# A change to a kernel

A Trainium2 kernel in raw Bass. Each change is traced through the code before it is run; then its result is given, and at the end why.

## The inputs

From the reference program:

~~~python
kernel_name = 'mk_xattn_seq_d4_seqx_r4_14c2b4'
~~~

The reference program's inputs, by name, type and shape:

~~~text
x: float32 [8, 256, 512]
ctx_2048: float32 [8, 256, 512]
mask_BxS2_ik0: int32 [8, 256]
L0_xattn_ln1_w: float32 [512]
L0_xattn_ln1_b: float32 [512]
L0_xattn_ln2_w: float32 [512]
L0_xattn_ln2_b: float32 [512]
L0_xattn_maa_x: float32 [512]
L0_xattn_maa_w1: float32 [512, 160]
L0_xattn_maa_w2: float32 [5, 32, 512]
L0_xattn_maa_stack: float32 [1, 5, 512]
L0_xattn_time_decay: float32 [512]
L0_xattn_td_w1: float32 [512, 64]
L0_xattn_td_w2: float32 [64, 512]
L0_xattn_u: float32 [32, 16, 1]
L0_xattn_Wr: float32 [512, 512]
L0_xattn_Wk: float32 [512, 512]
L0_xattn_Wv: float32 [512, 512]
L0_xattn_Wg: float32 [512, 512]
L0_xattn_Wo: float32 [512, 512]
L0_xattn_gn_w: float32 [512]
L0_xattn_gn_b: float32 [512]
L0_xattn_ffn_maa_k: float32 [512]
L0_xattn_ffn_maa_r: float32 [512]
L0_xattn_Wfk: float32 [512, 512]
L0_xattn_Wfr: float32 [512, 512]
L0_xattn_Wfv: float32 [512, 512]
L1_xattn_q_w: float32 [512, 512]
L1_xattn_q_b: float32 [512]
L1_xattn_kv_w: float32 [512, 1024]
L1_xattn_kv_b: float32 [1024]
L1_xattn_out_w: float32 [512, 512]
L1_xattn_out_b: float32 [512]
L1_xattn_postnorm_w: float32 [512]
L1_xattn_mlp_w1: float32 [512, 2048]
L1_xattn_mlp_b1: float32 [2048]
L1_xattn_mlp_w2: float32 [2048, 512]
L1_xattn_mlp_b2: float32 [512]
L2_xattn_ln1_w: float32 [512]
L2_xattn_ln1_b: float32 [512]
L2_xattn_ln2_w: float32 [512]
L2_xattn_ln2_b: float32 [512]
L2_xattn_maa_x: float32 [512]
L2_xattn_maa_w1: float32 [512, 160]
L2_xattn_maa_w2: float32 [5, 32, 512]
L2_xattn_maa_stack: float32 [5, 512]
L2_xattn_time_decay: float32 [512]
L2_xattn_decay_w1: float32 [512, 64]
L2_xattn_decay_w2: float32 [64, 512]
L2_xattn_faaaa: float32 [32, 16]
L2_xattn_Wr: float32 [512, 512]
L2_xattn_Wk: float32 [512, 512]
L2_xattn_Wv: float32 [512, 512]
L2_xattn_Wg: float32 [512, 512]
L2_xattn_Wo: float32 [512, 512]
L2_xattn_gn_w: float32 [512]
L2_xattn_gn_b: float32 [512]
L2_xattn_ffn_maa_k: float32 [512]
L2_xattn_ffn_maa_r: float32 [512]
L2_xattn_ffn_Wk: float32 [512, 512]
L2_xattn_ffn_Wr: float32 [512, 512]
L2_xattn_ffn_Wv: float32 [512, 512]
L3_xattn_w_q: float32 [512, 512]
L3_xattn_w_k: float32 [512, 512]
L3_xattn_w_v: float32 [512, 512]
L3_xattn_w_o: float32 [512, 512]
L3_xattn_alpha: float32 []
~~~

## The kernel

This version passes the check below. Parts that the changes do not touch are left out, as marked.

~~~python
import numpy as np
from contextlib import ExitStack
import concourse.bass as bass
from concourse import mybir
F32 = mybir.dt.float32
F32R = mybir.dt.float32r
I32 = mybir.dt.int32
ALU = mybir.AluOpType
ACT = mybir.ActivationFunctionType
AX = mybir.AxisListType.X
P = 128
E = 512
NC = E // P
B = 8
T = 256
TT = T // P
S = 16
HT = P // S
DM = 32
# ... lines 20 to 24 left out
NPAR = 16
# ... lines 26 to 30 left out
MIXES = {A_XK: (0, 0, F_XT), A_XW: (1, 1, F_W1), A_XR: (3, 2, A_PK), A_XG: (4, 3, A_PD1), A_XV: (2, 4, A_PR)}
# ... lines 32 to 36 left out
def up_to(n, per, k):
    return n * per + k
def wait(eng, sem, value):
    if not (isinstance(value, int) and value <= 0):
        eng.wait_ge(sem, value)
def wait_apart(eng, s, sem, value):
    eng.wait_ge(sem, value)
    eng.nop().then_inc(s["parted"], 1)
# ... lines 45 to 48 left out
        tt = t if u is None else u * 2 + t
        self.first_t, self.t, self.parity = t, tt, t % 2
        self.wkv, self.behind = 0 <= t < B, in_step(t, C_OT)
        self.ahead, self.first = in_step(t, A_XK), in_step(t, F_XT)
# ... lines 53 to 55 left out
        made = [sum(in_step(i, j) for i in range(-2, t) for j in range(p, NJ, 2)) + B * layer * NJ // 2
                for p in range(2)]
# ... lines 58 to 61 left out
    def fills_before(self, j):
        return self.fills[j % 2] + sum(in_step(self.first_t, i) for i in range(j % 2, j, 2))
# ... lines 64 to 73 left out
def rwkv_layer(nc, layer, k, sems, w, x_src, x_dst):
    ident, stT, s0, selr, red, head8 = k["ident"], k["stT"], k["s0"], k["selr"], k["red"], k["head8"]
    tag = f"r{layer}_"
    with ExitStack() as ctx:
        def sb(name, shape, dt=F32):
            return ctx.enter_context(nc.sbuf_tensor(tag + name, shape, dt))
        wr, wk, wv, wg, wo = (sb(n, [P, NC, E]) for n in ("wr", "wk", "wv", "wg", "wo"))
        wfk, wfr, wfv = (sb(n, [P, NC, E]) for n in ("wfk", "wfr", "wfv"))
        w1 = sb("w1", [P, NC, 5 * DM])
        w2 = sb("w2", [P, E])
# ... lines 84 to 86 left out
        par = sb("par", [P, NPAR, NC])
        decay = [sb(f"decay{i}", [P, NC, T + 1]) for i in range(2)]
        kT = [sb(f"kT{i}", [P, NC, T]) for i in range(2)]
# ... lines 90 to 105 left out
        small = sb("small", [P, 384])
# ... lines 107 to 114 left out
        nhalf = k["nhalf"]
# ... lines 116 to 122 left out
        xs = x_src.rearrange("b (s p) e -> b p s e", p=P)
        xd = x_dst.rearrange("b (s p) e -> b p s e", p=P)
# ... lines 125 to 129 left out
        with nc.Block() as block:
# ... lines 131 to 159 left out
                def free(st, j):
                    wait(pe, s[f"free{j % 2}"], st.fills_before(j))
                    return job_of(st, j)
                def transposes_cm(dst, src):
                    for c in range(NC):
                        for tt in range(TT):
                            m = pe.transpose(dst[:, c, tt * P:(tt + 1) * P], src[:, tt, c * P:(c + 1) * P], ident[:, :])
                    return m
# ... lines 168 to 172 left out
                def product_cm(dst, wt, x):
                    for o in range(NC):
                        for c in range(NC):
                            m = pe.matmul(dst[:, o, :], wt[:, c, o * P:(o + 1) * P], x[:, c, :],
                                          start=(c == 0), stop=(c == NC - 1))
                    return m
                def product_tm(dst, wt, x):
                    for tt in range(TT):
                        for c in range(NC):
                            m = pe.matmul(dst[:, tt, :], x[:, c, tt * P:(tt + 1) * P], wt[:, c, :],
                                          start=(c == 0), stop=(c == NC - 1))
                    return m
# ... lines 185 to 286 left out
            def _(act):
                act.wait_ge(s["weights"], up_to(layer, 16 * 14, 16 * 14))
                act.wait_ge(s["zeros"], up_to(layer, 7, 7))
                def dense(st, j):
                    dt_, dc = job_of(st, j)
                    q = st.parity
                    def made():
                        act.wait_ge(s["dense"], st.job(j))
# ... lines 295 to 305 left out
                    elif j in (C_XT, F_XT):
# ... lines 307 to 311 left out
                        for c in range(NC):
                            m = act.activation(dst[:, c, 1:T + 1], dc[:, c, :], ACT.Identity,
                                               bias=par[:, lb, c:c + 1], scale=par[:, lw, c:c + 1])
# ... lines 315 to 372 left out
                def read_o(st, c):
                    act.wait_ge(s["reduced"], up_to(st.nb, NG, 4 * c + 4))
                    if st.behind and c == 0:
                        act.wait_ge(s["hvar"], up_to(st.nc, 1, 1))
                    act.activation(oP[:, c, :], O[c % 2][:, 0:T], ACT.Copy).then_inc(s["o_read"], 1)
                def body(st):
# ... lines 379 to 396 left out
                pipeline(act, layer, body)
            @block.gpsimd
            def _(pool):
                pool.memset(w2g[:, :], 0.0).then_inc(s["zeros"], 1)
                pool.memset(td2[:, :], 0.0).then_inc(s["zeros"], 1)
                pool.memset(th[:, :, :], 0.0).then_inc(s["zeros"], 1)
                pool.memset(thg[:, :], 0.0).then_inc(s["zeros"], 1)
                pool.memset(td[:, :], 0.0).then_inc(s["zeros"], 1)
                pool.memset(decay[0][:, :, 0:1], 0.0).then_inc(s["zeros"], 1)
                pool.memset(decay[1][:, :, 0:1], 0.0).then_inc(s["zeros"], 1)
# ... lines 407 to 413 stand in the diff
                        _, mv, vare, rstd = norms["2"]
                        wait_apart(pool, s, s["moments2"], up_to(st.nc, 2, 2))
                        inverse_root(s["rstd2"], mv[:, :, 1], vare, rstd, st.nc, 1.0)
                    elif j in MIXES:
                        turn = MIXES[j][1]
                        pool.wait_ge(s["shift_mixed"], up_to(st.na, 20, 4 * turn + 4))
                        m = cm((m0, m1)[turn % 2])
                        pool.tensor_tensor(m, m, ext[:, :, 1:T + 1], ALU.add).then_inc(s["mixed"], 1)
# ... lines 422 to 425 left out
                def scale_heads(st):
                    pool.wait_ge(s["hrs"], up_to(st.nc, ROOT_STEPS, ROOT_STEPS))
                    v = c1[:, :].rearrange("p (h j) -> p h j", j=S)
                    pool.tensor_tensor(v, v, hrs.unsqueeze(2).broadcast_to([P, TT * NC * HT, S]),
                                       ALU.mult).then_inc(s["gn_scaled"], 1)
                def wkv(st, g):
                    if g in ON_POOL:
                        c = g // 4
                        pool.wait_ge(s["scanned"], up_to(st.nb, NG, g + 1))
                        pool.tensor_tensor(state[g % 2][:, :, :], state[g % 2][:, :, :],
                                           rT[st.parity][:, c:c + 1, :].broadcast_to([P, 4, T]),
                                           ALU.mult).then_inc(s["rs_pool"], 1)
                def body(st):
                    for g in range(NG):
                        if st.wkv:
                            wkv(st, g)
                        if st.first and C_FK in SLOTS[g]:
                            _, mv, vare, rstd = norms["1"]
# ... lines 444 to 462 left out
            def _(dve):
                dve.wait_ge(s["weights"], up_to(layer, 16 * 14, 16 * 14))
                def moments(x, n, which):
                    stats, mv, _, rstd = norms[which]
# ... lines 467 to 471 left out
                def normalise(x, out, n, which):
                    stats, mv, _, rstd = norms[which]
# ... lines 474 to 500 left out
                    def made():
                        dve.wait_ge(s["dense"], st.job(j))
# ... lines 503 to 608 left out
                def body(st):
# ... lines 610 to 632 left out
                    if st.ahead:
                        dve.wait_ge(s[f"free{A_VT % 2}"], st.read(A_VT))
# ... lines 635 to 644 left out
    return up_to(st.nb, len(mine), mine.index(g) + 1)
NH = 16
DH = 32
KEYS = 2 * T
KT = KEYS // P
F = 2048
NF = F // P
# ... lines 652 to 659 stand in the diff
        def sb(name, shape, dt=F32):
            return ctx.enter_context(nc.sbuf_tensor("l_" + name, shape, dt))
        wq, wk, wv, wo = (sb(n, [P, NC, E]) for n in ("wq", "wk", "wv", "wo"))
        w1 = sb("w1", [P, NC, F])
        w2 = sb("w2", [P, NF, E])
        par = sb("par", [P, 4 * NC + NF])
        out_b = sb("out_b", [P, E])
        b2 = sb("b2", [P, E])
# ... lines 668 to 734 stand in the diff
                    def done(m):
                        m.then_inc(s["l_dense"], 1)
                    def transposes_cm(dst, src):
                        for c in range(NC):
                            for tt in range(TT):
# ... lines 740 to 786 stand in the diff
                            pe.matmul(V[tt][:, :], qz[:, c, hh, tt * P:(tt + 1) * P], kT[:, c, :],
                                      start=True, stop=True).then_inc(s["l_scores"], 1)
                    def turn(h):
                        pe.wait_ge(s["l_exp"], up_to(n, TT * NH, TT * (h + 1)))
                        _, dc = free(L_P + h)
                        for kt in range(KT):
                            for tt in range(TT):
                                m = pe.transpose(dc[:, kt, tt * P:(tt + 1) * P],
                                                 probs[h % 2][tt][:, kt * P:(kt + 1) * P], ident[:, :])
# ... lines 796 to 803 stand in the diff
                            pe.wait_ge(s["l_o_read"], up_to(n, NC, c - 1))
                        for kt in range(KT):
                            for hh in range(4):
                                h = 4 * c + hh
# ... lines 808 to 880 stand in the diff
                        _, dc = made(L_P + h)
                        if h >= 8:
                            act.wait_ge(s["l_values"], up_to(n, NC, h // 4 - 1))
                        done(act.activation(ring[:, h % 8, :, :], dc, ACT.Copy), L_P + h)
# ... lines 885 to 944 stand in the diff
                        dve.wait_ge(s["l_dense"], made_value(n, j))
# ... lines 946 to 1006 stand in the diff
    scale = float(E) ** -0.5
    with ExitStack() as ctx:
        def sb(name, shape, dt=F32):
            return ctx.enter_context(nc.sbuf_tensor("x_" + name, shape, dt))
        wq, wk, wv, wo = (sb(n, [P, NC, E]) for n in ("wq", "wk", "wv", "wo"))
        wkq = sb("wkq", [P, NC, E])
        wvo = sb("wvo", [P, NC, E])
        alpha = sb("alpha", [P, 1])
        ctok = sb("ctok", [P, TT, E])
        xtok = sb("xtok", [P, TT, E])
        cT = sb("cT", [P, NC, T])
        xT = sb("xT", [P, NC, T])
        kT = sb("kT", [P, NC, T])
        v = sb("v", [P, TT, E])
        probs = sb("probs", [P, TT, T])
        pT = sb("pT", [P, TT, T])
        y = sb("y", [P, TT, E])
        small = sb("small", [P, 32])
        top, neg, total, inv, gain = (small[:, 4 * i:4 * i + TT] for i in range(5))
        D = k["D"]
        dcm = [d[:, :, :].rearrange("p b (c t) -> p (b c) t", t=T) for d in D]
        cs = ctx_dram.rearrange("b (s p) e -> b p s e", p=P)
        xs = x_src.rearrange("b (s p) e -> b p s e", p=P)
        yd = out.rearrange("b (s p) e -> b p s e", p=P)
        def made_value(n, j):
            return up_to(n, 7, j + 1 + 4)
        def fills_before(n, j):
            return up_to(n, 4 - j % 2, j // 2 + 2)
        def batch_end(eng, n):
            eng.nop().then_inc(s["x_batch_done"], 1)
            wait_apart(eng, s, s["x_batch_done"], up_to(n, 4, 4))
        with nc.Block() as block:
# ... lines 1039 to 1051 left out
            def _(pe):
# ... lines 1053 to 1065 left out
                def batch(n):
                    def free(j):
                        pe.wait_ge(s[f"x_free{j % 2}"], fills_before(n, j))
                        return D[j % 2], dcm[j % 2]
                    def evacuated(j):
                        pe.wait_ge(s[f"x_free{j % 2}"], fills_before(n, j) + 1)
                    def done(m):
                        m.then_inc(s["x_dense"], 1)
# ... lines 1074 to 1119 left out
            def _(act):
# ... lines 1121 to 1125 left out
                def batch(n):
                    def made(j):
                        act.wait_ge(s["x_dense"], made_value(n, j))
                        return D[j % 2], dcm[j % 2]
                    def done(m, j):
                        m.then_inc(s[f"x_free{j % 2}"], 1)
# ... lines 1132 to 1139 left out
                    for tt in range(TT):
                        m = act.activation(probs[:, tt, :], dt_[:, tt, 0:T], ACT.Exp, bias=neg[:, tt:tt + 1],
                                           scale=scale, accum_out=total[:, tt:tt + 1])
# ... lines 1143 to 1150 left out
            def _(dve):
                dve.wait_ge(s["x_weights"], 16 * 5)
                def batch(n):
                    def made(j):
                        dve.wait_ge(s["x_dense"], made_value(n, j))
                        return D[j % 2], dcm[j % 2]
# ... lines 1157 to 1159 left out
                    dve.tensor_reduce(top, dt_[:, :, 0:T], AX, ALU.max).then_inc(s["x_top"], 1)
                    dve.wait_ge(s["x_top"], up_to(n, 1, 1))
                    dve.tensor_scalar(neg, top, -scale, None, ALU.mult).then_inc(s["x_neg"], 1)
                    dve.wait_ge(s["x_free0"], fills_before(n, X_S) + 1)
                    dve.reciprocal(inv, total).then_inc(s["x_inv"], 1)
                    dve.wait_ge(s["x_inv"], up_to(n, 1, 1))
                    dve.tensor_scalar(gain, inv, alpha[:, 0:1], None, ALU.mult).then_inc(s["x_gain"], 1)
# ... lines 1167 to 1169 left out
                    for tt in range(TT):
                        m = dve.scalar_tensor_tensor(out=y[:, tt, :], in0=dt_[:, tt, :], scalar=gain[:, tt:tt + 1],
                                                     in1=xtok[:, tt, :], op0=ALU.mult, op1=ALU.add)
                        m.then_inc(s["x_y"], 1)
                    dve.wait_ge(s["x_y"], up_to(n, 2, 2))
                    dve.nop().then_inc(s["x_free0"], 1)
                with dve.Fori(0, B) as n:
                    batch(n)
                    batch_end(dve, n)
RWKV_SEMS = """weights zeros step_done dense free0 free1 spread kv s0_in wrep scanned rs rs_pool reduced o_read
# ... lines 1180 to 1186 stand in the diff
def four_layers(nc, t, out):
    scratch = [nc.dram_tensor(f"x_after_{i}", [B, T, E], F32, kind="Internal").ap() for i in range(3)]
    with ExitStack() as ctx:
        def sb(name, shape, dt=F32):
            return ctx.enter_context(nc.sbuf_tensor(name, shape, dt))
        s = {n: ctx.enter_context(nc.semaphore("s_" + n)) for n in ["constants", "rounded", "parted"] + RWKV_SEMS + LATENT_SEMS + CROSS_SEMS}
# ... lines 1193 to 1199 stand in the diff
        )
        with nc.sbuf_tensor("sel", [P, S, P], F32) as sel, nc.Block() as block:
            @block.sync
            def _(sp):
                for dst, name in ((k["ident"], "c_ident"), (sel, "c_sel"), (k["red"], "c_red"), (k["head8"], "c_head8"),
                                  (k["stT"], "state_rows"), (k["s0"], "state_heads")):
                    sp.dma_start(dst[tuple([slice(None)] * len(dst.shape))], t[name]).then_inc(s["constants"], 16)
                sp.wait_ge(s["constants"], 16 * 6)
            @block.vector
            def _(dve):
                dve.memset(k["nhalf"][:, :], -0.5).then_inc(s["rounded"], 1)
# ... lines 1211 to 1271 left out
~~~

## The check

Each version is built for the chip and then run in the instruction-level simulator with its race detector on. The run must end, and the outputs must be finite and agree with the reference within bounds. A version can fail by a data race, a semaphore race, a deadlock, NaN or inf, wrong values, a read of memory that it has not written, or a refusal by the build. The simulator fills memory that was never written with NaN and refuses most reads of bytes that still belong to an earlier tile.

## Change 1, to the kernel above

~~~diff
--- before.py
+++ after.py
@@ -407,7 +407,7 @@
                 def inverse_root(ssem, var, tmp, out, n, scale):
                     pool.tensor_scalar(tmp, var, scale, EPS, ALU.mult, ALU.add).then_inc(ssem, 1)
                     pool.wait_ge(ssem, up_to(n, 2, 1))
-                    pool.tensor_tensor(out, tmp, nhalf[:, 0:tmp.shape[1]], ALU.pow).then_inc(ssem, 1)
+                    pool.tensor_tensor(out, tmp, nhalf[:, :], ALU.pow).then_inc(ssem, 1)
                 def dense(st, j):
                     q = st.parity
                     if j == C_WO:
@@ -652,8 +652,21 @@
 RMS_EPS = 1e-6
 MASKED = -3e38
 QB, KB, VB, PW, B1 = 0, NC, 2 * NC, 3 * NC, 4 * NC
-L_CT, L_XT, L_Q, L_K, L_V, L_P, L_RT, L_RB, L_OUT, L_NT, L_H, L_M2 = 0, 1, 2, 3, 5, 7, 23, 24, 25, 26, 27, 31
-NJ_L = 32
+L_Q, L_KX, L_VX, L_P = 0, 1, 2, 3
+L_CT, L_RT, L_KC, L_RB, L_KC2, L_OUT, L_VC, L_VC2, L_NT, L_XT = range(L_P + NH, L_P + NH + 10)
+L_H = L_XT + 1
+L_M2 = L_H + 4
+NJ_L = L_M2 + 1
+L_NEXT = (L_CT, L_KC, L_KC2, L_VC, L_VC2, L_XT)
+def in_latent(n, j):
+    if not isinstance(n, int):
+        return True
+    return n + 1 < B if j in L_NEXT else n >= 0
+def latent_jobs(n, j, buffers):
+    before = sum(i % 2 in buffers for i in L_NEXT) if not isinstance(n, int) or n >= 0 else 0
+    per = NJ_L // 2 * len(buffers)
+    own = sum(in_latent(n, i) for i in range(j) if i % 2 in buffers)
+    return (n * per if not isinstance(n, int) or n >= 0 else 0) + (before + own)
 def latent_layer(nc, k, s, w, ctx_dram, mask, x_src, x_dst):
     ident, nhalf = k["ident"], k["nhalf"]
     with ExitStack() as ctx:
@@ -668,67 +681,86 @@
         expand = sb("expand", [NH, E])
         ctok = sb("ctok", [P, TT, E])
         xtok = sb("xtok", [P, TT, E])
-        maski = sb("maski", [P, T], I32)
+        xnew = sb("xnew", [P, TT, E])
         maskb = sb("maskb", [P, KEYS])
+        maski = maskb[:, 0:T].bitcast(I32)
         hT = sb("hT", [P, NC, KEYS])
         qz = sb("qz", [P, NC, 4, T])
         kT = sb("kT", [P, NC, KEYS])
         v = sb("v", [P, KT, E])
         probs = [[sb(f"probs{i}{j}", [P, KEYS]) for j in range(TT)] for i in range(2)]
         ring = sb("ring", [P, 8, KT, T])
-        small = sb("small", [P, 256])
-        top = small[:, 0:TT * NH]
-        neg = small[:, 32:32 + TT * NH]
-        total = small[:, 64:64 + TT * NH]
-        inv = small[:, 96:96 + TT * NH]
-        squares = small[:, 128:130]
-        meane = small[:, 132:134]
-        rstd = small[:, 136:138]
-        invT = sb("invT", [NH, T])
+        small = sb("small", [P, 80])
+        top = small[:, 0:2 * TT]
+        neg = small[:, 4:4 + 2 * TT]
+        squares, meane, rstd = (small[:, o:o + TT] for o in (8, 10, 12))
+        total = small[:, 16:16 + TT * NH]
+        inv = small[:, 48:48 + TT * NH]
+        invT = probs[0][0][0:NH, 0:T]
         D, V, O = k["D"], k["V"], k["O"]
         dcm = [d[:, :, :].rearrange("p b (c t) -> p (b c) t", t=T) for d in D]
         hidden = ring[:, 0:4, :, :].rearrange("p a c t -> p (a c) t")
-        xb = ctok
-        aT = hT[:, :, 0:T]
+        cT, xT = hT[:, :, 0:T], hT[:, :, T:KEYS]
+        aT = xT
         attended = ring[:, 4, :, :].rearrange("p c t -> p (c t)").rearrange("p (s e) -> p s e", s=TT)
-        scratch = ring[:, 5, :, :].rearrange("p c t -> p (c t)").rearrange("p (s e) -> p s e", s=TT)
+        xb = scratch = ring[:, 5, :, :].rearrange("p c t -> p (c t)").rearrange("p (s e) -> p s e", s=TT)
         xn = ring[:, 6, :, :].rearrange("p c t -> p (c t)").rearrange("p (s e) -> p s e", s=TT)
         xnT = ring[:, 7, :, :]
         cs = ctx_dram.rearrange("b (s p) e -> b p s e", p=P)
         xs = x_src.rearrange("b (s p) e -> b p s e", p=P)
         xd = x_dst.rearrange("b (s p) e -> b p s e", p=P)
         def made_value(n, j):
-            return up_to(n, NJ_L, j + 1)
+            return latent_jobs(n, j, (0, 1)) + 1
         def fills_before(n, j):
-            return up_to(n, NJ_L // 2, j // 2)
+            return latent_jobs(n, j, (j % 2,))
+        def batches(eng, body):
+            body(-1)
+            with eng.Fori(0, B - 1) as n:
+                body(n)
+            body(B - 1)
         def batch_end(eng, n):
             eng.nop().then_inc(s["l_batch_done"], 1)
             wait_apart(eng, s, s["l_batch_done"], up_to(n, 5, 5))
         with nc.Block() as block:
             @block.sync
             def _(sp):
-                for dst, name in ((wq, "wq"), (wk, "wk"), (wv, "wv"), (wo, "wo"), (w1, "w1"), (w2, "w2")):
+                for dst, name in ((wk, "wk"), (wv, "wv"), (wq, "wq")):
                     sp.dma_start(dst[:, :, :], w[name].rearrange("(c p) n -> p c n", p=P)).then_inc(s["l_weights"], 16)
                 sp.dma_start(par[:, :], w["par"]).then_inc(s["l_weights"], 16)
-                sp.dma_start(expand[:, :], w["expand"]).then_inc(s["l_weights"], 16)
                 sp.dma_start(out_b[:, :], w["out_b"].partition_broadcast(P)).then_inc(s["l_weights"], 16)
                 sp.dma_start(b2[:, :], w["b2"].partition_broadcast(P)).then_inc(s["l_weights"], 16)
-                with sp.Fori(0, B) as n:
-                    sp.dma_start(ctok[:, :, :], cs[n]).then_inc(s["l_ctx"], 16)
-                    sp.dma_start(xtok[:, :, :], xs[n]).then_inc(s["l_x"], 16)
-                    sp.dma_start(maski[:, :], mask[n].partition_broadcast(P)).then_inc(s["l_mask"], 16)
+                sp.dma_start(ctok[:, :, :], cs[0]).then_inc(s["l_ctx"], 16)
+                sp.dma_start(xtok[:, :, :], xs[0]).then_inc(s["l_x"], 16)
+                sp.dma_start(maski, mask[0].partition_broadcast(P)).then_inc(s["l_mask"], 16)
+                sp.dma_start(wo[:, :, :], w["wo"].rearrange("(c p) n -> p c n", p=P)).then_inc(s["l_late_weights"], 16)
+                sp.dma_start(expand[:, :], w["expand"]).then_inc(s["l_late_weights"], 16)
+                for dst, name in ((w1, "w1"), (w2, "w2")):
+                    sp.dma_start(dst[:, :, :], w[name].rearrange("(c p) n -> p c n", p=P)).then_inc(s["l_late_weights"], 16)
+                def batch(n):
+                    if in_latent(n, L_CT):
+                        wait_apart(sp, s, s["l_dense"], latent_jobs(n, L_Q, (0, 1)))
+                        wait_apart(sp, s, s["l_ctx"], up_to(n, 16, 16))
+                        sp.dma_start(ctok[:, :, :], cs[n + 1]).then_inc(s["l_ctx"], 16)
+                        wait_apart(sp, s, s["l_masked"], up_to(n, TT * NH, TT * NH))
+                        wait_apart(sp, s, s["l_mask"], up_to(n, 16, 16))
+                        sp.dma_start(maski, mask[n + 1].partition_broadcast(P)).then_inc(s["l_mask"], 16)
+                        wait_apart(sp, s, s["l_biased"], up_to(n, 1, 1))
+                        wait_apart(sp, s, s["l_x"], up_to(n, 16, 16))
+                        sp.dma_start(xtok[:, :, :], xs[n + 1]).then_inc(s["l_x"], 16)
+                    batch_end(sp, n)
                     wait_apart(sp, s, s["l_new"], up_to(n, 1, 1))
-                    sp.dma_start(xd[n], xtok[:, :, :]).then_inc(s["l_stored"], 16)
-                    sp.wait_ge(s["l_stored"], up_to(n, 16, 16))
-                    batch_end(sp, n)
+                    sp.dma_start(xd[n], xnew[:, :, :]).then_inc(s["l_stored"], 16)
+                with sp.Fori(0, B - 1) as n:
+                    batch(n)
+                batch(B - 1)
+                sp.wait_ge(s["l_stored"], up_to(B - 1, 16, 16))
             @block.tensor
             def _(pe):
-                pe.wait_ge(s["l_weights"], 16 * 10)
+                pe.wait_ge(s["l_weights"], 16 * 6)
                 pe.wait_ge(s["l_zeros"], 2)
                 def batch(n):
                     def free(j):
-                        if j >= 2:
-                            pe.wait_ge(s[f"l_free{j % 2}"], fills_before(n, j))
+                        wait(pe, s[f"l_free{j % 2}"], fills_before(n, j))
                         return D[j % 2], dcm[j % 2]
                     def evacuated(j):
                         pe.wait_ge(s[f"l_free{j % 2}"], fills_before(n, j) + 1)
@@ -740,47 +772,23 @@
                                 m = pe.transpose(dst[:, c, tt * P:(tt + 1) * P], src[:, tt, c * P:(c + 1) * P],
                                                  ident[:, :])
                         return m
-                    def product_tm(dst, wt, x, n_in):
-                        for tt in range(TT):
+                    def product_cm(dst, wt, x, tiles):
+                        for i, o in enumerate(tiles):
+                            for c in range(NC):
+                                m = pe.matmul(dst[:, i, :], wt[:, c, o * P:(o + 1) * P], x[:, c, :],
+                                              start=(c == 0), stop=(c == NC - 1))
+                        return m
+                    def product_tm(dst, wt, x, n_in, tiles=range(TT)):
+                        for tt in tiles:
                             for c in range(n_in):
                                 m = pe.matmul(dst[:, tt, :], x[:, c, tt * P:(tt + 1) * P], wt[:, c, :],
                                               start=(c == 0), stop=(c == n_in - 1))
                         return m
-                    pe.wait_ge(s["l_ctx"], up_to(n, 16, 16))
-                    _, dc = free(L_CT)
-                    done(transposes_cm(dc, ctok))
-                    pe.wait_ge(s["l_x"], up_to(n, 16, 16))
-                    _, dc = free(L_XT)
-                    done(transposes_cm(dc, xtok))
-                    evacuated(L_XT)
-                    _, dc = free(L_Q)
-                    for o in range(NC):
-                        for c in range(NC):
-                            m = pe.matmul(dc[:, o, :], wq[:, c, o * P:(o + 1) * P], hT[:, c, T:KEYS],
-                                          start=(c == 0), stop=(c == NC - 1))
-                    done(m)
-                    for half in range(2):
-                        dt_, _ = free(L_K + half)
-                        for i in range(2):
-                            o = 2 * half + i
-                            for c in range(NC):
-                                m = pe.matmul(dt_[:, i, :], wk[:, c, o * P:(o + 1) * P], hT[:, c, :],
-                                              start=(c == 0), stop=(c == NC - 1))
-                        done(m)
-                    for half in range(2):
-                        dt_, _ = free(L_V + half)
-                        for i in range(2):
-                            kt = 2 * half + i
-                            for c in range(NC):
-                                m = pe.matmul(dt_[:, i, :], hT[:, c, kt * P:(kt + 1) * P], wv[:, c, :],
-                                              start=(c == 0), stop=(c == NC - 1))
-                        done(m)
                     def scores(h):
                         c, hh = h // 4, h % 4
                         if h == 0:
                             evacuated(L_Q)
-                            evacuated(L_K)
-                            evacuated(L_K + 1)
+                            evacuated(L_KX)
                         for tt in range(TT):
                             if h >= 1:
                                 pe.wait_ge(s["l_masked"], up_to(n, TT * NH, TT * (h - 1) + tt + 1))
@@ -796,8 +804,7 @@
                         done(m)
                     def values(c):
                         if c == 0:
-                            evacuated(L_V)
-                            evacuated(L_V + 1)
+                            evacuated(L_VX)
                         evacuated(L_P + 4 * c + 2)
                         evacuated(L_P + 4 * c + 3)
                         if c >= 2:
@@ -808,73 +815,93 @@
                                 m = pe.matmul(O[c % 2][DH * hh:DH * hh + DH, 0:T], v[:, kt, h * DH:(h + 1) * DH],
                                               ring[:, h % 8, kt, :], start=(kt == 0), stop=(kt == KT - 1))
                         m.then_inc(s["l_values"], 1)
-                    for h in range(NH + 2):
-                        if h < NH:
-                            scores(h)
-                        if 1 <= h <= NH:
-                            turn(h - 1)
-                        if h >= 5 and (h - 5) % 4 == 0:
-                            values((h - 5) // 4)
-                    dt_, _ = free(L_RT)
-                    pe.wait_ge(s["l_inv"], up_to(n, 1, 1))
-                    for tt in range(TT):
-                        m = pe.transpose(dt_[0:NH, 0, tt * P:(tt + 1) * P], inv[:, tt * NH:(tt + 1) * NH], ident[:, :])
-                    done(m)
-                    evacuated(L_RT)
-                    _, dc = free(L_RB)
-                    for c in range(NC):
-                        m = pe.matmul(dc[:, c, :], expand[:, c * P:(c + 1) * P], invT[:, :], start=True, stop=True)
-                    done(m)
-                    dt_, _ = free(L_OUT)
-                    pe.wait_ge(s["l_attended"], up_to(n, NC, NC))
-                    done(product_tm(dt_, wo, aT, NC))
-                    _, dc = free(L_NT)
-                    pe.wait_ge(s["l_normed"], up_to(n, 2, 2))
-                    done(transposes_cm(dc, xn))
-                    evacuated(L_NT)
-                    for part in range(4):
-                        _, dc = free(L_H + part)
-                        for i in range(4):
-                            o = 4 * part + i
-                            for c in range(NC):
-                                m = pe.matmul(dc[:, i, :], w1[:, c, o * P:(o + 1) * P], xnT[:, c, :],
-                                              start=(c == 0), stop=(c == NC - 1))
+                    this, more = in_latent(n, L_Q), in_latent(n, L_CT)
+                    if this:
+                        _, dc = free(L_Q)
+                        done(product_cm(dc, wq, xT, range(NC)))
+                        _, dc = free(L_KX)
+                        done(product_cm(dc, wk, xT, range(NC)))
+                        dt_, _ = free(L_VX)
+                        done(product_tm(dt_, wv, xT, NC))
+                        for h in range(NH + 2):
+                            if h < NH:
+                                scores(h)
+                            if 1 <= h <= NH:
+                                turn(h - 1)
+                            if h >= 5 and (h - 5) % 4 == 0:
+                                values((h - 5) // 4)
+                    if more:
+                        pe.wait_ge(s["l_ctx"], up_to(n + 1, 16, 16))
+                        _, dc = free(L_CT)
+                        done(transposes_cm(dc, ctok))
+                    if this:
+                        dt_, _ = free(L_RT)
+                        pe.wait_ge(s["l_inv"], up_to(n, 1, 1))
+                        for tt in range(TT):
+                            m = pe.transpose(dt_[0:NH, 0, tt * P:(tt + 1) * P], inv[:, tt * NH:(tt + 1) * NH], ident[:, :])
                         done(m)
-                    dt_, _ = free(L_M2)
-                    evacuated(L_H + 2)
-                    evacuated(L_H + 3)
-                    done(product_tm(dt_, w2, hidden, NF))
-                with pe.Fori(0, B) as n:
-                    batch(n)
-                    pe.wait_ge(s["l_dense"], made_value(n, L_M2))
-                    batch_end(pe, n)
+                    if more:
+                        evacuated(L_CT)
+                        _, dc = free(L_KC)
+                        done(product_cm(dc, wk, cT, (0, 1)))
+                    if this:
+                        pe.wait_ge(s["l_late_weights"], 16 * 4)
+                        evacuated(L_RT)
+                        _, dc = free(L_RB)
+                        for c in range(NC):
+                            m = pe.matmul(dc[:, c, :], expand[:, c * P:(c + 1) * P], invT, start=True, stop=True)
+                        done(m)
+                    if more:
+                        _, dc = free(L_KC2)
+                        done(product_cm(dc, wk, cT, (2, 3)))
+                    if this:
+                        dt_, _ = free(L_OUT)
+                        pe.wait_ge(s["l_attended"], up_to(n, NC, NC))
+                        done(product_tm(dt_, wo, aT, NC))
+                    if more:
+                        for tt, j in enumerate((L_VC, L_VC2)):
+                            dt_, _ = free(j)
+                            done(product_tm(dt_, wv, cT, NC, (tt,)))
+                    if this:
+                        _, dc = free(L_NT)
+                        pe.wait_ge(s["l_normed"], up_to(n, 2, 2))
+                        done(transposes_cm(dc, xn))
+                    if more:
+                        pe.wait_ge(s["l_x"], up_to(n + 1, 16, 16))
+                        _, dc = free(L_XT)
+                        done(transposes_cm(dc, xtok))
+                    if this:
+                        evacuated(L_NT)
+                        for part in range(4):
+                            _, dc = free(L_H + part)
+                            done(product_cm(dc, w1, xnT, range(4 * part, 4 * part + 4)))
+                        dt_, _ = free(L_M2)
+                        evacuated(L_H + 2)
+                        evacuated(L_H + 3)
+                        done(product_tm(dt_, w2, hidden, NF))
+                        pe.wait_ge(s["l_dense"], made_value(n, L_M2))
+                        batch_end(pe, n)
+                    else:
+                        evacuated(L_XT)
+                batches(pe, batch)
             @block.scalar
             def _(act):
-                act.wait_ge(s["l_weights"], 16 * 10)
+                act.wait_ge(s["l_weights"], 16 * 6)
                 def batch(n):
                     def made(j):
                         act.wait_ge(s["l_dense"], made_value(n, j))
                         return D[j % 2], dcm[j % 2]
                     def done(m, j):
                         m.then_inc(s[f"l_free{j % 2}"], 1)
-                    _, dc = made(L_CT)
-                    done(act.activation(hT[:, :, 0:T], dc, ACT.Copy), L_CT)
-                    _, dc = made(L_XT)
-                    done(act.activation(hT[:, :, T:KEYS], dc, ACT.Copy), L_XT)
-                    for half in range(2):
-                        dt_, _ = made(L_K + half)
-                        for i in range(2):
-                            o = 2 * half + i
-                            m = act.activation(kT[:, o, :], dt_[:, i, :], ACT.Identity, bias=par[:, KB + o:KB + o + 1])
-                        done(m, L_K + half)
-                    for half in range(2):
-                        dt_, _ = made(L_V + half)
-                        done(act.activation(v[:, 2 * half:2 * half + 2, :], dt_[:, :, :], ACT.Copy), L_V + half)
+                    def keys(j, src, dst, tiles):
+                        for i, o in enumerate(tiles):
+                            m = act.activation(dst[:, o, :], src[:, i, :], ACT.Identity, bias=par[:, KB + o:KB + o + 1])
+                        done(m, j)
                     def exps(h):
                         act.wait_ge(s["l_neg"], up_to(n, NH, h + 1))
                         for tt in range(TT):
                             p_ = probs[h % 2][tt]
-                            act.activation(p_[:, :], p_[:, :], ACT.Exp, bias=neg[:, TT * h + tt:TT * h + tt + 1],
+                            act.activation(p_[:, :], p_[:, :], ACT.Exp, bias=neg[:, TT * (h % 2) + tt:TT * (h % 2) + tt + 1],
                                            scale=1.0 / DH, accum_out=total[:, tt * NH + h:tt * NH + h + 1])\
                                .then_inc(s["l_exp"], 1)
                     def evacuate(h):
@@ -885,60 +912,90 @@
                     def read_o(c):
                         act.wait_ge(s["l_values"], up_to(n, NC, c + 1))
                         act.activation(aT[:, c, :], O[c % 2][:, 0:T], ACT.Copy).then_inc(s["l_o_read"], 1)
-                    for h in range(NH + 2):
-                        if h < NH:
-                            exps(h)
-                        if 1 <= h <= NH and (h - 1) % 2 == 0:
-                            evacuate(h - 1)
-                        if h >= 6 and (h - 6) % 4 == 0:
-                            read_o((h - 6) // 4)
-                    read_o(NC - 1)
-                    dt_, _ = made(L_RT)
-                    done(act.activation(invT[:, :], dt_[0:NH, 0, 0:T], ACT.Copy), L_RT)
-                    act.wait_ge(s["l_scaled"], up_to(n, 1, 1))
-                    for c in range(NC):
-                        act.activation(aT[:, c, :], aT[:, c, :], ACT.Identity, bias=par[:, VB + c:VB + c + 1])\
-                           .then_inc(s["l_attended"], 1)
-                    act.wait_ge(s["l_residual"], up_to(n, 1, 1))
-                    for tt in range(TT):
-                        act.activation(scratch[:, tt, :], attended[:, tt, :], ACT.Square,
-                                       accum_out=squares[:, tt:tt + 1]).then_inc(s["l_squares"], 1)
-                    _, dc = made(L_NT)
-                    for c in range(NC):
-                        m = act.activation(xnT[:, c, :], dc[:, c, :], ACT.Copy, scale=par[:, PW + c:PW + c + 1])
-                    done(m, L_NT)
-                    for part in range(4):
-                        _, dc = made(L_H + part)
-                        for i in range(4):
-                            o = 4 * part + i
-                            m = act.activation(hidden[:, o, :], dc[:, i, :], ACT.Gelu_apprx_tanh,
-                                               bias=par[:, B1 + o:B1 + o + 1])
-                        done(m, L_H + part)
-                with act.Fori(0, B) as n:
-                    batch(n)
-                    act.wait_ge(s[f"l_free{(L_H + 3) % 2}"], fills_before(n, L_H + 3) + 1)
-                    batch_end(act, n)
+                    this, more = in_latent(n, L_Q), in_latent(n, L_CT)
+                    if this:
+                        _, dc = made(L_KX)
+                        keys(L_KX, dc, kT[:, :, T:KEYS], range(NC))
+                        dt_, _ = made(L_VX)
+                        done(act.activation(v[:, TT:KT, :], dt_[:, :, :], ACT.Copy), L_VX)
+                        for h in range(NH + 2):
+                            if h < NH:
+                                exps(h)
+                            if 1 <= h <= NH and (h - 1) % 2 == 0:
+                                evacuate(h - 1)
+                            if h >= 6 and (h - 6) % 4 == 0:
+                                read_o((h - 6) // 4)
+                        read_o(NC - 1)
+                    if more:
+                        _, dc = made(L_CT)
+                        done(act.activation(cT, dc, ACT.Copy), L_CT)
+                    if this:
+                        dt_, _ = made(L_RT)
+                        done(act.activation(invT, dt_[0:NH, 0, 0:T], ACT.Copy), L_RT)
+                    if more:
+                        _, dc = made(L_KC)
+                        keys(L_KC, dc, kT[:, :, 0:T], (0, 1))
+                    if this:
+                        act.wait_ge(s["l_scaled"], up_to(n, 1, 1))
+                        for c in range(NC):
+                            act.activation(aT[:, c, :], aT[:, c, :], ACT.Identity, bias=par[:, VB + c:VB + c + 1])\
+                               .then_inc(s["l_attended"], 1)
+                    if more:
+                        _, dc = made(L_KC2)
+                        keys(L_KC2, dc, kT[:, :, 0:T], (2, 3))
+                    if this:
+                        act.wait_ge(s["l_residual"], up_to(n, 1, 1))
+                        for tt in range(TT):
+                            act.activation(scratch[:, tt, :], attended[:, tt, :], ACT.Square,
+                                           accum_out=squares[:, tt:tt + 1]).then_inc(s["l_squares"], 1)
+                    if more:
+                        for tt, j in enumerate((L_VC, L_VC2)):
+                            dt_, _ = made(j)
+                            done(act.activation(v[:, tt, :], dt_[:, tt, :], ACT.Copy), j)
+                    if this:
+                        _, dc = made(L_NT)
+                        for c in range(NC):
+                            m = act.activation(xnT[:, c, :], dc[:, c, :], ACT.Copy, scale=par[:, PW + c:PW + c + 1])
+                        done(m, L_NT)
+                        for part in range(4):
+                            _, dc = made(L_H + part)
+                            for i in range(4):
+                                o = 4 * part + i
+                                m = act.activation(hidden[:, o, :], dc[:, i, :], ACT.Gelu_apprx_tanh,
+                                                   bias=par[:, B1 + o:B1 + o + 1])
+                            done(m, L_H + part)
+                        act.wait_ge(s[f"l_free{(L_H + 3) % 2}"], fills_before(n, L_H + 3) + 1)
+                        batch_end(act, n)
+                batches(act, batch)
             @block.gpsimd
             def _(pool):
                 pool.memset(qz[:, :, :, :], 0.0).then_inc(s["l_zeros"], 1)
                 pool.memset(maskb[:, T:KEYS], 0.0).then_inc(s["l_zeros"], 1)
-                pool.wait_ge(s["l_weights"], 16 * 10)
-                with pool.Fori(0, B) as n:
+                pool.wait_ge(s["l_weights"], 16 * 6)
+                def batch(n, first):
+                    if not first:
+                        wait_apart(pool, s, s["l_stored"], up_to(n - 1, 16, 16))
                     pool.wait_ge(s["l_x"], up_to(n, 16, 16))
-                    pool.wait_ge(s["l_dense"], made_value(n, L_XT))
                     for tt in range(TT):
-                        pool.tensor_tensor(xb[:, tt, :], xtok[:, tt, :], out_b[:, :], ALU.add)
-                        m = pool.tensor_tensor(xtok[:, tt, :], xtok[:, tt, :], b2[:, :], ALU.add)
-                    m.then_inc(s["l_biased"], 1)
+                        pool.tensor_tensor(xnew[:, tt, :], xtok[:, tt, :], b2[:, :], ALU.add).then_inc(s["l_xnew"], 1)
+                    pool.wait_ge(s["l_values"], up_to(n, NC, NC))
+                    for tt in range(TT):
+                        pool.tensor_tensor(xb[:, tt, :], xtok[:, tt, :], out_b[:, :], ALU.add).then_inc(s["l_xb"], 1)
+                    pool.wait_ge(s["l_xnew"], up_to(n, TT, TT))
+                    pool.wait_ge(s["l_xb"], up_to(n, TT, TT))
+                    pool.nop().then_inc(s["l_biased"], 1)
                     wait_apart(pool, s, s["l_squares"], up_to(n, 2, 2))
                     pool.tensor_scalar(meane, squares, 1.0 / E, RMS_EPS, ALU.mult, ALU.add).then_inc(s["l_rstd"], 1)
                     pool.wait_ge(s["l_rstd"], up_to(n, 2, 1))
-                    pool.tensor_tensor(rstd, meane, nhalf[:, 0:2], ALU.pow).then_inc(s["l_rstd"], 1)
+                    pool.tensor_tensor(rstd, meane, nhalf[:, :], ALU.pow).then_inc(s["l_rstd"], 1)
                     pool.wait_ge(s["l_rstd"], up_to(n, 2, 2))
                     batch_end(pool, n)
+                batch(0, True)
+                with pool.Fori(1, B) as n:
+                    batch(n, False)
             @block.vector
             def _(dve):
-                dve.wait_ge(s["l_weights"], 16 * 10)
+                dve.wait_ge(s["l_weights"], 16 * 6)
                 dve.wait_ge(s["l_zeros"], 2)
                 def batch(n):
                     def made(j):
@@ -946,61 +1003,66 @@
                         return D[j % 2], dcm[j % 2]
                     def done(m, j):
                         m.then_inc(s[f"l_free{j % 2}"], 1)
-                    dve.wait_ge(s["l_mask"], up_to(n, 16, 16))
-                    dve.tensor_scalar(maskb[:, 0:T], maski[:, :], 0.0, MASKED, ALU.is_equal, ALU.mult)\
-                       .then_inc(s["l_bias"], 1)
-                    _, dc = made(L_Q)
-                    for hh in range(4):
-                        r = slice(DH * hh, DH * hh + DH)
-                        m = dve.tensor_tensor(qz[r, :, hh, :], dc[r, :, :],
-                                              par[r, QB:QB + NC].unsqueeze(2).broadcast_to([DH, NC, T]), ALU.add)
-                    done(m, L_Q)
-                    dve.wait_ge(s["l_bias"], up_to(n, 1, 1))
                     def mask_and_max(h):
                         if h >= 2:
                             dve.wait_ge(s["l_dense"], made_value(n, L_P + h - 2))
                         for tt in range(TT):
                             wait_apart(dve, s, s["l_scores"], up_to(n, TT * NH, TT * h + tt + 1))
                             dve.tensor_tensor_reduce(probs[h % 2][tt][:, :], V[tt][:, :], maskb[:, :], 1.0, MASKED,
-                                                     ALU.add, ALU.max, top[:, TT * h + tt:TT * h + tt + 1])\
+                                                     ALU.add, ALU.max, top[:, TT * (h % 2) + tt:TT * (h % 2) + tt + 1])\
                                .then_inc(s["l_masked"], 1)
                         dve.wait_ge(s["l_masked"], up_to(n, TT * NH, TT * h + TT))
-                        dve.tensor_scalar(neg[:, TT * h:TT * h + TT], top[:, TT * h:TT * h + TT], -1.0 / DH, None,
-                                          ALU.mult).then_inc(s["l_neg"], 1)
+                        at = slice(TT * (h % 2), TT * (h % 2) + TT)
+                        dve.tensor_scalar(neg[:, at], top[:, at], -1.0 / DH, None, ALU.mult).then_inc(s["l_neg"], 1)
                     def evacuate(h):
                         _, dc = made(L_P + h)
                         if h >= 8:
                             dve.wait_ge(s["l_values"], up_to(n, NC, h // 4 - 1))
                         done(dve.tensor_copy(ring[:, h % 8, :, :], dc), L_P + h)
-                    for h in range(NH + 2):
-                        if h < NH:
-                            mask_and_max(h)
-                        if 1 <= h <= NH and (h - 1) % 2 == 1:
-                            evacuate(h - 1)
-                    dve.wait_ge(s["l_exp"], up_to(n, TT * NH, TT * NH))
-                    dve.reciprocal(inv, total).then_inc(s["l_inv"], 1)
-                    _, dc = made(L_RB)
-                    dve.wait_ge(s["l_o_read"], up_to(n, NC, NC))
-                    m = dve.tensor_tensor(aT[:, :, :], aT[:, :, :], dc, ALU.mult)
-                    done(m, L_RB)
-                    dve.wait_ge(s[f"l_free{L_RB % 2}"], fills_before(n, L_RB) + 1)
-                    dve.nop().then_inc(s["l_scaled"], 1)
-                    dt_, _ = made(L_OUT)
-                    dve.wait_ge(s["l_biased"], up_to(n, 1, 1))
-                    done(dve.tensor_tensor(attended, xb[:, :, :], dt_[:, :, :], ALU.add), L_OUT)
-                    dve.wait_ge(s[f"l_free{L_OUT % 2}"], fills_before(n, L_OUT) + 1)
-                    dve.nop().then_inc(s["l_residual"], 1)
-                    dve.wait_ge(s["l_rstd"], up_to(n, 2, 2))
-                    for tt in range(TT):
-                        dve.tensor_scalar(xn[:, tt, :], attended[:, tt, :], rstd[:, tt:tt + 1], None, ALU.mult)\
-                           .then_inc(s["l_normed"], 1)
-                    dt_, _ = made(L_M2)
-                    done(dve.tensor_tensor(xtok[:, :, :], xtok[:, :, :], dt_[:, :, :], ALU.add), L_M2)
-                    dve.wait_ge(s[f"l_free{L_M2 % 2}"], fills_before(n, L_M2) + 1)
-                    dve.nop().then_inc(s["l_new"], 1)
-                with dve.Fori(0, B) as n:
-                    batch(n)
-                    batch_end(dve, n)
+                    this, more = in_latent(n, L_Q), in_latent(n, L_CT)
+                    if this:
+                        dve.wait_ge(s["l_mask"], up_to(n, 16, 16))
+                        dve.tensor_scalar(maskb[:, 0:T], maski, 0.0, MASKED, ALU.is_equal, ALU.mult)\
+                           .then_inc(s["l_bias"], 1)
+                        _, dc = made(L_Q)
+                        for hh in range(4):
+                            r = slice(DH * hh, DH * hh + DH)
+                            m = dve.tensor_tensor(qz[r, :, hh, :], dc[r, :, :],
+                                                  par[r, QB:QB + NC].unsqueeze(2).broadcast_to([DH, NC, T]), ALU.add)
+                        done(m, L_Q)
+                        dve.wait_ge(s["l_bias"], up_to(n, 1, 1))
+                        for h in range(NH + 2):
+                            if h < NH:
+                                mask_and_max(h)
+                            if 1 <= h <= NH and (h - 1) % 2 == 1:
+                                evacuate(h - 1)
+                        dve.wait_ge(s["l_exp"], up_to(n, TT * NH, TT * NH))
+                        dve.reciprocal(inv, total).then_inc(s["l_inv"], 1)
+                        _, dc = made(L_RB)
+                        dve.wait_ge(s["l_o_read"], up_to(n, NC, NC))
+                        m = dve.tensor_tensor(aT[:, :, :], aT[:, :, :], dc, ALU.mult)
+                        done(m, L_RB)
+                        dve.wait_ge(s[f"l_free{L_RB % 2}"], fills_before(n, L_RB) + 1)
+                        dve.nop().then_inc(s["l_scaled"], 1)
+                        dt_, _ = made(L_OUT)
+                        dve.wait_ge(s["l_biased"], up_to(n, 1, 1))
+                        done(dve.tensor_tensor(attended, xb[:, :, :], dt_[:, :, :], ALU.add), L_OUT)
+                        dve.wait_ge(s[f"l_free{L_OUT % 2}"], fills_before(n, L_OUT) + 1)
+                        dve.nop().then_inc(s["l_residual"], 1)
+                        dve.wait_ge(s["l_rstd"], up_to(n, 2, 2))
+                        for tt in range(TT):
+                            dve.tensor_scalar(xn[:, tt, :], attended[:, tt, :], rstd[:, tt:tt + 1], None, ALU.mult)\
+                               .then_inc(s["l_normed"], 1)
+                    if more:
+                        _, dc = made(L_XT)
+                        done(dve.tensor_copy(xT, dc), L_XT)
+                    if this:
+                        dt_, _ = made(L_M2)
+                        done(dve.tensor_tensor(xnew[:, :, :], xnew[:, :, :], dt_[:, :, :], ALU.add), L_M2)
+                        dve.wait_ge(s[f"l_free{L_M2 % 2}"], fills_before(n, L_M2) + 1)
+                        dve.nop().then_inc(s["l_new"], 1)
+                        batch_end(dve, n)
+                batches(dve, batch)
 X_CT, X_XT, X_K, X_V, X_S, X_PT, X_O = range(7)
 def cross_layer(nc, k, s, w, ctx_dram, x_src, out):
     ident = k["ident"]
@@ -1180,7 +1242,7 @@
 x_residual x_new x_stored x_loaded centred squared hsum hvar hve hrs gn_scaled gated stats1 moments1 rstd1 normed1
 stats2 moments2 rstd2 normed2 shifted1 shifted2 mix0 mix2 kk tanh1 shift_mixed mixed tanh_d decay v v_high
 v_low g_tanh ruk""".split()
-LATENT_SEMS = """l_batch_done l_weights l_zeros l_ctx l_x l_mask l_bias l_dense l_free0 l_free1 l_scores l_masked
+LATENT_SEMS = """l_batch_done l_weights l_late_weights l_xb l_xnew l_zeros l_ctx l_x l_mask l_bias l_dense l_free0 l_free1 l_scores l_masked
 l_neg l_exp l_values l_o_read l_inv l_scaled l_attended l_residual l_squares l_biased l_rstd l_normed l_new
 l_stored""".split()
 CROSS_SEMS = """x_batch_done x_weights x_ctx x_x x_dense x_free0 x_free1 x_top x_neg x_inv x_gain x_y x_out""".split()
@@ -1193,7 +1255,7 @@
         k = dict(
             ident=sb("ident", [P, P]), stT=sb("stT", [P, B, 2, NC]), s0=sb("s0", [P, B, NC, S]),
             selr=sb("selr", [P, S, P], F32R), red=sb("red", [P, 4, 32]), head8=sb("head8", [P, HT]),
-            nhalf=sb("nhalf", [P, 64]),
+            nhalf=sb("nhalf", [P, TT]),
             D=[ctx.enter_context(nc.psum_tensor(f"D{i}", [P, 2, 512], F32)) for i in range(2)],
             V=[ctx.enter_context(nc.psum_tensor(f"V{i}", [P, 512], F32)) for i in range(2)],
             O=[ctx.enter_context(nc.psum_tensor(f"O{i}", [P, 512], F32)) for i in range(2)],
~~~

### Trace

1. The hunks in order.
 - `inverse_root` takes `nhalf[:, :]` in place of a slice.
 - Latent jobs are renumbered: Q 0, KX 1, VX 2, P 3..18, CT 19, RT 20, KC 21, RB 22, KC2 23, OUT 24, VC 25, VC2 26, NT 27, XT 28, H 29..32, M2 33, NJ_L 34. `in_latent` and `latent_jobs` are new.
 - SBUF: `xnew` is added. `maski` lies in `maskb`, `invT` in `probs[0][0]`, `xb` in ring slot 5, `aT` in the x half of `hT`. `small` is 80 wide.
 - SP prefetches context, mask and x. Weights are split over `l_weights` (6) and `l_late_weights` (4).
 - PE, ACT and DVE run batches -1, 0..6 and 7. Pool runs 0, then 1..7.
 - Three semaphores are added; `nhalf` becomes [P, TT].

2. Do the job counts match what PE issues? Batch -1 issues CT, KC, KC2, VC, VC2, XT: 6 jobs, odd 4 (19, 21, 23, 25), even 2 (26, 28). A middle batch issues 34, 17 per parity. `latent_jobs` gives 34n+6 at the start of batch n, 17n+2 for D[0] and 17n+4 for D[1]. Batch 7 has 28 jobs, so M2's value is 6+238+28 = 272, equal to PE's total. In source order PE issues Q, KX, VX, turns, CT, RT, KC, RB, KC2, OUT, VC, VC2, NT, XT, H, M2, the numeric order. The counts agree.

3. Batch -1 by hand. `free(L_CT)` has value 0 and `wait` skips it. `l_ctx` is awaited at 16, met by the first load. `evacuated(L_CT)` waits free1 >= 1, KC waits 1, KC2 waits 2, VC waits 3, VC2 waits 0 on free0, XT waits 1, and `evacuated(L_XT)` waits 2. ACT frees CT, KC, KC2, VC, VC2; DVE frees XT. Batch 0 then waits free0 >= 2 for Q and free1 >= 4 for KX, which covers `v[:, 0, :]` as well. Before that point `wk`, `wv`, `wq`, `par`, `out_b` and `b2` are complete under 16*6. `wo`, `expand`, `w1` and `w2` are first read at or after RB, behind `l_late_weights` 64.

4. Could PE, ACT and DVE block one another in the second half of a batch?
 - CT goes to ACT, RT to ACT, KC to ACT. RB needs only RT evacuated; DVE then posts `l_scaled`.
 - KC2 needs KC freed, which ACT does before its `l_scaled` wait.
 - OUT needs `l_attended`, which ACT posts before KC2. VC needs KC2 freed: ACT does that before waiting `l_residual`, which DVE posts from OUT.
 - VC2 needs OUT freed. NT needs VC freed and `l_normed`; ACT issues the squares before VC, so Pool's root proceeds.
 - XT needs VC2 freed and `l_x` at 16(n+2). SP issues that load after `l_biased` n+1, which Pool posts after the values of batch n.
 - H at 30 needs XT freed by DVE, which comes after `l_normed` in DVE's stream.
 No cycle.

5. Are the reloads safe?
 - `ctok`: SP waits `l_dense` >= 34n+6, past batch n's CT and XT jobs, both issued one batch earlier. `xb` no longer uses `ctok`, so PE is its only reader.
 - `xtok`: the same wait covers PE. Pool's four reads finish before its nop on `l_biased`, because it waits `l_xnew` and `l_xb` first.
 - `maski`: SP waits `l_masked` >= 32(n+1), all reads of `maskb`. DVE converts in place after `l_mask` >= 16(n+1), with the same 4-byte element for input and output and an exact overlap, so a split over two ports still reads each element before writing it. `l_bias` is awaited before the first `mask_and_max`. Pool's memset covers only T:KEYS.

6. `xnew`: Pool writes it after `l_stored` >= 16n, so the previous store has read it. DVE's M2 add follows `l_biased`, which follows the awaited `l_xnew`. SP stores after `l_new`, posted behind the free1 wait. SP joins the batch barrier before its store, so that store crosses into the next batch, but Pool's wait guards it. The last store is awaited at 128. Two stores cannot be in flight together, since `l_new` of n+1 depends on Pool having seen store n.

7. Does `aT = xT` destroy a live operand? Batch n reads xT in Q, KX and VX. `read_o(0)` writes after `l_values`, later on PE, and the Trainium skill (TensorE page) states that matmuls complete in program order. OUT reads aT, then the XT job comes later on PE, and DVE overwrites only after `made(L_XT)`. cT is rewritten after `made(L_CT)`, past VC2 of the previous batch. kT and v context halves are rewritten after jobs that follow all scores and `values(3)` (h = 17). Every overlap closes.

8. `invT` over `probs[0][0]`: head 14 was its last user; turn(14) precedes RT on PE and ACT waits RT. RB reads it after `evacuated(L_RT)`. The next DVE write is past the barrier. `xb` in slot 5: Pool waits `l_values` >= 4(n+1), so head 13's data has been read. ACT's square output over the same bytes waits `l_residual`, after DVE read `xb`. Slots 4, 6, 7 and 0..3 are likewise written after `values(3)`.

9. `top` and `neg` now rotate over two heads. Does head h overwrite `neg` before ACT reads head h-2? `mask_and_max(h)` waits `made_value(n, L_P + h - 2)`; turn(h-2) waited `l_exp` for that head, and the exps waited `l_neg`. That orders both the `top` and the `neg` reuse. Heads 0 and 1 stand behind the batch barrier. Columns 0:4, 4:8, 8:14, 16:48 and 48:80 are disjoint within 80.

10. Values: KC writes chunks 0, 1 into kT 0, 1, and KC2 writes chunks 2, 3, reading `dc[:, i]` as PE wrote it. VC writes and reads `dt_[:, 0]` of D[1], VC2 `dt_[:, 1]` of D[0]. KX fills T:KEYS and VX fills `v[:, 2:4]`. Context stays in the first 256 keys, where the mask applies.

11. Space, per partition. Constants: 512+256+2048+8192+512+32+8 = 11560. Latent: weights 98304, `par` 128, three vectors 6144, three token tiles 12288, `maskb` 2048, `hT` 8192, `qz` 16384, `kT` 8192, `v` 8192, `probs` 8192, `ring` 32768, `small` 320 = 201152. Total 212712 against about 212,800, the about 208 KiB usable that the Trainium skill gives for SBUF. About 100 bytes remain; padding `nhalf` to 32 bytes takes 24 of them. The build fits by this sum, narrowly; any builder reserve is not shown.

12. `nhalf` has 2 columns. The printed norm roots use `mv[:, :, 1]` and the latent `meane`, both two wide by the printed token layout. The 64-wide `hrs` root stands in left-out lines; if it reads 64 columns of `nhalf`, the build would break. The printed Pool code only waits on `hrs` with `ROOT_STEPS`, and nothing printed shows such a read.

13. Barrier: five engines each post once for batches 0..7; batch -1 posts nothing on any engine. Pool's eight batches match SP's 7+1. `l_free` increments from ACT and DVE alternate only through PE's `free`, so each value has a single source.

14. Forecast: no ordering or count fault follows from the printed lines. The riskiest new access is DVE's write of the next batch's xT over aT, closed by `made(L_XT)` behind OUT on PE. What remains is the narrow space and the unseen use of `nhalf`, both build refusals.

Verdict before the run: it passes the check (chance of passing: 82 in 100).

### Result

The version passed the check.

## Why change 1 passed

A near version failed with a data race:

~~~text
RaceCondition: Single-core race (core 0)
WRITE(l_ctok) without proper synchronization with prior op WRITE(l_ctok) that updates s_l_ctx to 16, but this WRITE only waited on s_l_ctx >= 0. Both are SDMA packets (numbered per (queue, engine) ring, over the whole run, in the order their producers registered them): prior is packets on HWDGE queue of SP (qSPDynamicHW) engines 0,1,2,3,4,5,6,7,8,9,10,11,12,13,14,15 (#50 on engine 0); current is packets on HWDGE queue of SP (qSPDynamicHW) engines 0,1,2,3,4,5,6,7,8,9,10,11,12,13,14,15 (#57 on engine 0): same ring (engine 0), but no packet from #50 up to (not including) #57 carries DMB or WB, an [cut]
[cut]
~~~

From that version to this one:

~~~diff
--- before.py
+++ after.py
@@ -739,8 +739,12 @@
                 def batch(n):
                     if in_latent(n, L_CT):
+                        wait_apart(sp, s, s["l_dense"], latent_jobs(n, L_Q, (0, 1)))
+                        wait_apart(sp, s, s["l_ctx"], up_to(n, 16, 16))
                         sp.dma_start(ctok[:, :, :], cs[n + 1]).then_inc(s["l_ctx"], 16)
                         wait_apart(sp, s, s["l_masked"], up_to(n, TT * NH, TT * NH))
+                        wait_apart(sp, s, s["l_mask"], up_to(n, 16, 16))
                         sp.dma_start(maski, mask[n + 1].partition_broadcast(P)).then_inc(s["l_mask"], 16)
                         wait_apart(sp, s, s["l_biased"], up_to(n, 1, 1))
+                        wait_apart(sp, s, s["l_x"], up_to(n, 16, 16))
                         sp.dma_start(xtok[:, :, :], xs[n + 1]).then_inc(s["l_x"], 16)
                     batch_end(sp, n)
~~~

The place where it could most easily break is SP's prefetch into the single `ctok` buffer, on the first trip at n = 0. The prologue load of `cs[0]` raises `l_ctx` to 16. The next `ctok` load, `cs[n + 1]`, has no `batch_end` before it.

In the near version that load followed with no wait. Its message names this pair: the prior `WRITE(l_ctok)` "updates s_l_ctx to 16", while the current one "only waited on s_l_ctx >= 0". It adds that both are on the same ring, but that no packet from the first up to the second carries DMB or WB. The DMA page agrees: two DMAs on one queue are not ordered, and only the full completion count is.

Here SP first waits for `latent_jobs(n, L_Q, (0, 1))`. At n = 0 that is `l_dense` >= 6, which PE reaches only after waiting `l_ctx` >= 16 and issuing the `ctok` transposes. This also protects PE's read. `up_to(n, 16, 16)` then makes SP wait for `l_ctx` >= 16 itself.

The added `l_mask` and `l_x` waits do the same for `maski` and `xtok`. There `l_masked` and `l_biased` already imply the loads through DVE and Pool. Which single added wait would suffice is not run.

On a chip. No chip run of this version is shown, and a pass in the simulator leaves that open.

The trace in hindsight. The forecast was right. Step 5 decided it: it closes the `ctok` reload with `l_dense` >= 34n+6, which is 6 at n = 0 and stands behind PE's own `l_ctx` wait. It does not mention SP's direct waits on `l_ctx`, `l_mask` and `l_x`, nor the write-after-write pair that the near version's message reports. Step 14 ranks another access as riskiest.

The recounts hold: 272 jobs, 212712 bytes with about 100 left, and 128 for the last store.

Step 12 rested on left-out lines for the `hrs` root, and step 11 left a builder reserve open. The pass settles both doubts for the build.

To carry over. When loads are prefetched into one buffer on one DMA queue, check at the first trip that the reload waits for the earlier load's full count and for its last reader. Queue order supplies neither when that reader is an engine, as PE is here, and the end-of-batch barrier does not yet stand before that reload.
